# Left-edge column of the output moved for the ordinary tiles from three Pool passes to two ScalarE products and one Pool add, with the reload wait and one DVE step reordered to match

A Trainium2 kernel in raw Bass, reviewed for correctness before it was run.

## The reference

~~~python
import numpy as np
import jax
import jax.numpy as jnp
def _softmax(x, axis=-1):
    return jax.nn.softmax(x, axis=axis)
def _gelu(x):
    return jax.nn.gelu(x, approximate=True)
def _silu(x):
    return jax.nn.silu(x)
def _sigmoid(x):
    return jax.nn.sigmoid(x)
def _layernorm(x, axis=-1, eps=1e-05):
    m = jnp.mean(x, axis=axis, keepdims=True)
    v = jnp.var(x, axis=axis, keepdims=True)
    return (x - m) / jnp.sqrt(v + eps)
def _scatter_add(tgt, idx, src, axis=0):
    return tgt.at[idx].add(src)
def _segment_sum(src, seg, n):
    return jax.ops.segment_sum(src, seg, n)
kernel_name = 'mk_conv_seq_d2_conv_nchw192_r2_f984e7'
def setup_inputs(seed: int=0):
    np.random.seed(seed)
    _w = jnp.asarray
    def _rec_inputs():
        import jax
        import jax.numpy as jnp
        _gk = jax.random.key(seed)
        x = -0.0001476 + 0.9999 * jax.random.normal(jax.random.fold_in(_gk, 1), (32, 96, 56, 56), jnp.float32)
        return x
    x = _rec_inputs()
    def _L0_conv_setup():
        import jax, jax.numpy as jnp
        import numpy as np
        C = 96
        DCT = 7
        EPS = 1e-05
        LOW_X = [0, 0, 1, 1, 0, 2, 2, 1, 2, 0, 3, 4, 0, 1, 3, 0, 1, 2, 3, 4, 5, 0, 1, 2, 3, 4, 5, 6, 1, 2, 3, 4]
        LOW_Y = [0, 1, 0, 1, 2, 0, 1, 2, 2, 3, 0, 0, 4, 3, 1, 5, 4, 3, 2, 1, 0, 6, 5, 4, 3, 2, 1, 0, 6, 5, 4, 3]
        def _dct_basis():
            t = jnp.arange(DCT, dtype=jnp.float32)
            fx = jnp.array(LOW_X, dtype=jnp.float32)
            fy = jnp.array(LOW_Y, dtype=jnp.float32)
            def bf(freq):
                r = jnp.cos(jnp.pi * freq[:, None] * (t[None, :] + 0.5) / DCT) / jnp.sqrt(jnp.float32(DCT))
                return jnp.where(freq[:, None] == 0, r, r * jnp.sqrt(jnp.float32(2.0)))
            bx, by = (bf(fx), bf(fy))
            return bx[:, :, None] * by[:, None, :]
        key = jax.random.key(seed)
        ks = jax.random.split(key, 16)
        n, h, w = (32, 56, 56)
        return {'x': jax.random.normal(ks[0], (n, C, h, w), jnp.float32), 'wg1': jax.random.normal(ks[1], (32, C), jnp.float32) * (2.0 / C) ** 0.5, 'bn2_g': jax.random.uniform(ks[2], (32,), jnp.float32, 0.8, 1.2), 'bn2_b': jax.random.normal(ks[3], (32,), jnp.float32) * 0.1, 'bn2_m': jax.random.normal(ks[4], (32,), jnp.float32) * 0.1, 'bn2_v': jax.random.uniform(ks[5], (32,), jnp.float32, 0.5, 1.5), 'wg2': jax.random.normal(ks[6], (32, 32), jnp.float32) * (2.0 / 32) ** 0.5, 'bg2': jax.random.normal(ks[7], (32,), jnp.float32) * 0.1, 'beta': jax.random.uniform(ks[8], (1,), jnp.float32, 0.05, 0.25), 'w1d': jax.random.normal(ks[9], (C, C, 3), jnp.float32) * (2.0 / (3 * C)) ** 0.5, 'b1d': jax.random.normal(ks[10], (C,), jnp.float32) * 0.1, 'bn1_g': jax.random.uniform(ks[11], (C,), jnp.float32, 0.8, 1.2), 'bn1_b': jax.random.normal(ks[12], (C,), jnp.float32) * 0.1, 'bn1_m': jax.random.normal(ks[13], (C,), jnp.float32) * 0.1, 'bn1_v': jax.random.uniform(ks[14], (C,), jnp.float32, 0.5, 1.5)}
    _L0_conv_all = _L0_conv_setup()
    _L0_conv_in = {k: v for k, v in _L0_conv_all.items() if k in ('wg1', 'bn2_g', 'bn2_b', 'bn2_m', 'bn2_v', 'wg2', 'bg2', 'beta', 'w1d', 'b1d', 'bn1_g', 'bn1_b', 'bn1_m', 'bn1_v')}
    del _L0_conv_all
    def _L1_conv_setup():
        import jax, jax.numpy as jnp
        import numpy as np
        DIM = 96
        K = 3
        RED = 4
        B, H, W = (4, 128, 128)
        EPS = 1e-05
        def _make_mask():
            m = np.ones((DIM, 1, K, K), np.float32)
            m[:, :, K // 2, K // 2:] = 0.0
            m[:, :, K // 2 + 1:] = 0.0
            return jnp.asarray(m)
        MASK = _make_mask()
        key = jax.random.key(seed)
        ks = jax.random.split(key, 4)
        r = DIM // RED
        return {'x': jax.random.normal(ks[0], (B, DIM, H, W), jnp.float32), 'w1': jax.random.normal(ks[1], (r, DIM), jnp.float32) * 0.05, 'gamma': jnp.ones((r,), jnp.float32), 'beta': jnp.zeros((r,), jnp.float32), 'running_mean': jnp.zeros((r,), jnp.float32), 'running_var': jnp.ones((r,), jnp.float32), 'w2': jax.random.normal(ks[2], (DIM * K * K, r), jnp.float32) * 0.05, 'b2': jnp.zeros((DIM * K * K,), jnp.float32), 'bias': jnp.zeros((DIM,), jnp.float32)}
    _L1_conv_all = _L1_conv_setup()
    _L1_conv_in = {k: v for k, v in _L1_conv_all.items() if k in ('w1', 'gamma', 'beta', 'running_mean', 'running_var', 'w2', 'b2', 'bias')}
    del _L1_conv_all
    return {'x': x, 'L0_conv_wg1': _L0_conv_in['wg1'], 'L0_conv_bn2_g': _L0_conv_in['bn2_g'], 'L0_conv_bn2_b': _L0_conv_in['bn2_b'], 'L0_conv_bn2_m': _L0_conv_in['bn2_m'], 'L0_conv_bn2_v': _L0_conv_in['bn2_v'], 'L0_conv_wg2': _L0_conv_in['wg2'], 'L0_conv_bg2': _L0_conv_in['bg2'], 'L0_conv_beta': _L0_conv_in['beta'], 'L0_conv_w1d': _L0_conv_in['w1d'], 'L0_conv_b1d': _L0_conv_in['b1d'], 'L0_conv_bn1_g': _L0_conv_in['bn1_g'], 'L0_conv_bn1_b': _L0_conv_in['bn1_b'], 'L0_conv_bn1_m': _L0_conv_in['bn1_m'], 'L0_conv_bn1_v': _L0_conv_in['bn1_v'], 'L1_conv_w1': _L1_conv_in['w1'], 'L1_conv_gamma': _L1_conv_in['gamma'], 'L1_conv_beta': _L1_conv_in['beta'], 'L1_conv_running_mean': _L1_conv_in['running_mean'], 'L1_conv_running_var': _L1_conv_in['running_var'], 'L1_conv_w2': _L1_conv_in['w2'], 'L1_conv_b2': _L1_conv_in['b2'], 'L1_conv_bias': _L1_conv_in['bias']}
def reference(x, L0_conv_wg1, L0_conv_bn2_g, L0_conv_bn2_b, L0_conv_bn2_m, L0_conv_bn2_v, L0_conv_wg2, L0_conv_bg2, L0_conv_beta, L0_conv_w1d, L0_conv_b1d, L0_conv_bn1_g, L0_conv_bn1_b, L0_conv_bn1_m, L0_conv_bn1_v, L1_conv_w1, L1_conv_gamma, L1_conv_beta, L1_conv_running_mean, L1_conv_running_var, L1_conv_w2, L1_conv_b2, L1_conv_bias):
    import jax
    import jax.numpy as jnp
    def _L0_conv_ref(x, wg1, bn2_g, bn2_b, bn2_m, bn2_v, wg2, bg2, beta, w1d, b1d, bn1_g, bn1_b, bn1_m, bn1_v):
        import jax, jax.numpy as jnp
        import numpy as np
        C = 96
        DCT = 7
        EPS = 1e-05
        LOW_X = [0, 0, 1, 1, 0, 2, 2, 1, 2, 0, 3, 4, 0, 1, 3, 0, 1, 2, 3, 4, 5, 0, 1, 2, 3, 4, 5, 6, 1, 2, 3, 4]
        LOW_Y = [0, 1, 0, 1, 2, 0, 1, 2, 2, 3, 0, 0, 4, 3, 1, 5, 4, 3, 2, 1, 0, 6, 5, 4, 3, 2, 1, 0, 6, 5, 4, 3]
        def _dct_basis():
            t = jnp.arange(DCT, dtype=jnp.float32)
            fx = jnp.array(LOW_X, dtype=jnp.float32)
            fy = jnp.array(LOW_Y, dtype=jnp.float32)
            def bf(freq):
                r = jnp.cos(jnp.pi * freq[:, None] * (t[None, :] + 0.5) / DCT) / jnp.sqrt(jnp.float32(DCT))
                return jnp.where(freq[:, None] == 0, r, r * jnp.sqrt(jnp.float32(2.0)))
            bx, by = (bf(fx), bf(fy))
            return bx[:, :, None] * by[:, None, :]
        n, c, h, w = x.shape
        g = jnp.einsum('nchw,oc->nohw', x, wg1)
        g = (g - bn2_m[None, :, None, None]) * (bn2_g / jnp.sqrt(bn2_v + EPS))[None, :, None, None] + bn2_b[None, :, None, None]
        g = jax.nn.relu(g).mean(axis=(2, 3))
        xg = g @ wg2.T + bg2
        xg = jax.nn.relu(jnp.tanh(xg)) + beta
        xg0 = jax.lax.stop_gradient(xg[0])
        s = xg0.sum()
        p_mid = jnp.round(xg0[:31] / s * c)
        param = jnp.concatenate([jnp.zeros(1, jnp.float32), p_mid, (jnp.float32(c) - p_mid.sum())[None]])
        ch = jnp.arange(c, dtype=jnp.float32)
        basis = _dct_basis()
        filt = jnp.zeros((c, DCT, DCT), jnp.float32)
        for i in range(32):
            m = (ch >= param[i]) & (ch < param[i + 1])
            filt = jnp.where(m[:, None, None], basis[i], filt)
        xp = x.reshape(n, c, DCT, h // DCT, DCT, w // DCT).mean(axis=(3, 5))
        y = jnp.sum(xp * filt[None], axis=(2, 3))
        y = y @ w1d[:, :, 1].T + b1d
        y = (y - bn1_m) * (bn1_g / jnp.sqrt(bn1_v + EPS)) + bn1_b
        y = jax.nn.relu(y)
        return x * y[:, :, None, None] + x
    def _L1_conv_ref(x, w1, gamma, beta, running_mean, running_var, w2, b2, bias):
        import jax, jax.numpy as jnp
        import numpy as np
        DIM = 96
        K = 3
        RED = 4
        B, H, W = (4, 128, 128)
        EPS = 1e-05
        def _make_mask():
            m = np.ones((DIM, 1, K, K), np.float32)
            m[:, :, K // 2, K // 2:] = 0.0
            m[:, :, K // 2 + 1:] = 0.0
            return jnp.asarray(m)
        MASK = _make_mask()
        b, c, h, w = x.shape
        pooled = x.mean(axis=(2, 3))
        t = pooled @ w1.T
        t = gamma * (t - running_mean) * jax.lax.rsqrt(running_var + EPS) + beta
        t = jax.nn.relu(t)
        wt = t @ w2.T + b2
        wt = wt.reshape(b * DIM, 1, K, K) * jnp.tile(MASK, (b, 1, 1, 1))
        out = jax.lax.conv_general_dilated(x.reshape(1, b * c, h, w), wt, window_strides=(1, 1), padding=((1, 1), (1, 1)), feature_group_count=b * DIM, dimension_numbers=('NCHW', 'OIHW', 'NCHW'))
        out = out + jnp.tile(bias, (b,))[None, :, None, None]
        return out.reshape(b, c, h, w)
    def _gn(v, G=32, eps=1e-05):
        B_, C_, H_, W_ = v.shape
        g = v.reshape(B_, G, C_ // G, H_, W_)
        m = jnp.mean(g, axis=(2, 3, 4), keepdims=True)
        s = jnp.var(g, axis=(2, 3, 4), keepdims=True)
        return ((g - m) / jnp.sqrt(s + eps)).reshape(v.shape)
    def _ln_c(v, eps=1e-06):
        m = jnp.mean(v, axis=1, keepdims=True)
        s = jnp.var(v, axis=1, keepdims=True)
        return (v - m) / jnp.sqrt(s + eps)
    def _ln_t(v, eps=1e-05):
        m = jnp.mean(v, axis=-1, keepdims=True)
        s = jnp.var(v, axis=-1, keepdims=True)
        return (v - m) / jnp.sqrt(s + eps)
    def _to_tokens(v):
        B_, C_, H_, W_ = v.shape
        return v.reshape(B_, C_, H_ * W_).transpose(0, 2, 1)
    def _from_tokens(t, like):
        B_, C_, H_, W_ = like.shape
        return t.transpose(0, 2, 1).reshape(B_, C_, H_, W_)
    x = _L0_conv_ref(x, L0_conv_wg1, L0_conv_bn2_g, L0_conv_bn2_b, L0_conv_bn2_m, L0_conv_bn2_v, L0_conv_wg2, L0_conv_bg2, L0_conv_beta, L0_conv_w1d, L0_conv_b1d, L0_conv_bn1_g, L0_conv_bn1_b, L0_conv_bn1_m, L0_conv_bn1_v)
    x = _L1_conv_ref(x, L1_conv_w1, L1_conv_gamma, L1_conv_beta, L1_conv_running_mean, L1_conv_running_var, L1_conv_w2, L1_conv_b2, L1_conv_bias)
    return x
_drawn_inputs = setup_inputs
def setup_inputs(seed=0):
    import zlib
    import numpy as np
    out = dict(_drawn_inputs(seed))
    spreads = {'L1_conv_gamma': (1.0, 0.2),
     'L1_conv_beta': (0.0, 0.1),
     'L1_conv_running_mean': (0.0, 0.1),
     'L1_conv_running_var': (1.0, 0.6),
     'L1_conv_b2': (0.0, 0.1),
     'L1_conv_bias': (0.0, 0.1)}
    factors = {'L0_conv_wg1': 5.063,
     'L0_conv_bn2_g': 6.095,
     'L0_conv_bn2_v': 4.202,
     'L0_conv_wg2': 3.75,
     'L0_conv_bg2': 5.367,
     'L0_conv_w1d': 3.513,
     'L0_conv_bn1_g': 4.579,
     'L0_conv_bn1_v': 4.308,
     'L1_conv_w1': 3.489}
    for name, (base, spread) in spreads.items():
        noise = np.random.default_rng([zlib.crc32(name.encode()), seed]).standard_normal(out[name].shape)
        drawn = base * np.exp(spread * noise) if base else spread * noise
        out[name] = jnp.asarray(drawn.astype(out[name].dtype))
    for name, factor in factors.items():
        out[name] = (out[name] * factor).astype(out[name].dtype)
    return out
~~~

## The kernel before

This version passed the check below.

Parts that the change does not touch are left out, as marked.

~~~python
from contextlib import ExitStack
import concourse.bass as bass
from concourse import mybir
NIMG, C, H, W = 32, 96, 56, 56
HW = H * W
P = 128
QUAD = 32
PER = C // QUAD
GROUP = P // QUAD
NGROUP = NIMG // GROUP
TILES = NGROUP * PER
DCT = 7
BLK = H // DCT
CELLS = DCT * DCT
NF = 32
RED = 24
HID = 32
TAPS = 4
LEFT_UP, UP, RIGHT_UP, LEFT = 0, 1, 2, 3
EPS = 1e-05
ROUND = 12582912.0
PAD = W
BANK = 512
IN_BUFS = 9
OUT_BUFS = 4
ROWS = (27, 18, 11, 0)
TAIL_ROWS = (24, 16, 9, 7)
LAST_ROWS = (25, 16, 10, 5)
AHEAD_FOLD = 6
BANK_A, BANK_B, BANK_D, BANK_S = 0, 2, 4, 7
D_FIRST = BANK // W
D_EDGE = BANK - D_FIRST * W
AHEAD = 5
QUARTER = HW // 4
GATE_HALF = QUARTER // 2
HEAD_FOLDED = (0, 4, 3)
HEAD_PART = 5
ONCE = (4, 5)
E_GATE1 = 0
E_GATE2 = E_GATE1 + NF
E_CHAN = E_GATE2 + NF
E_GATE = E_CHAN + 5
E_HID = E_GATE + 6
E_END = E_HID + 4
N_ONES = 0
N_SHIFT = N_ONES + NF
N_TRI = N_SHIFT + 2 * NF
N_EDGE = N_TRI + NF
N_CHAN = N_EDGE + 2
N_BASIS = N_CHAN + C
N_TAP = N_BASIS + CELLS
N_END = N_TAP + TAPS * C
W_BIAS = 0
W_MIX = W_BIAS + PER
W_HIDE = W_MIX + PER * C
W_IDENT = W_HIDE + HID
W_IMAGE = W_IDENT + P
W_PICK = W_IMAGE + GROUP
W_SPREAD = W_PICK + (2 * PER - 1) * QUAD
W_END = W_SPREAD + PER * P
S_MIXED = 0
S_TOTAL = S_MIXED + GROUP
S_HIDDEN = S_TOTAL + GROUP
S_TAPS = S_HIDDEN + GROUP
S_SPREAD = S_TAPS + TAPS * GROUP
S_MASK = S_SPREAD + PER * TAPS * GROUP
S_FILT = S_MASK + GROUP
S_GATE2 = S_FILT + PER * CELLS
S_SUM = S_GATE2 + 1
S_BOUNDS = S_SUM + 1
S_LATER = S_BOUNDS + 2
S_ABOVE = S_LATER + C
S_END = S_ABOVE + C
def tail(k):
    return k >= TILES - AHEAD_FOLD
def split(k):
# ... lines 77 to 79 left out
def top_b(k):
    return split(k)[0]
def top_a(k):
    return top_b(k) + split(k)[1]
def top_p(k):
    return top_a(k) + split(k)[2]
def chunks(rows):
    return [(0, (rows + 1) // 2), ((rows + 1) // 2, rows)]
def build(nc, x, early, narrow, wide, out):
    fp32 = mybir.dt.float32
    ALU = mybir.AluOpType
    ACT = mybir.ActivationFunctionType
    AX = mybir.AxisListType
# ... lines 93 to 95 left out
    with ExitStack() as ctx:
        def sb(name, shape):
            return ctx.enter_context(nc.sbuf_tensor(name, shape, fp32))
        def sem(name):
            return ctx.enter_context(nc.semaphore(name))
# ... lines 101 to 161 left out
        banks = ctx.enter_context(nc.psum_tensor("banks", [P, 8, BANK], fp32))
        def two_banks(bank, rows):
            first = (rows + 1) // 2
            return banks[:, bank:bank + 2, :].rearrange("p b f -> p (b f)")[:, BANK - first * W:BANK + (rows - first) * W]
        def acc_a(k):
            return two_banks(BANK_A, top_p(k) - top_a(k))
        def acc_b(k):
            return two_banks(BANK_B, top_a(k) - top_b(k))
        def acc_d(k, first, end):
            return banks[:, BANK_D:BANK_S, :].rearrange("p b f -> p (b f)")[:, D_EDGE + first * W:D_EDGE + end * W]
# ... lines 172 to 184 left out
        p_above = small[0:NF, S_ABOVE:S_END]
        def grid(k):
            return xin[:, k % IN_BUFS, :].rearrange("p (r c) -> p r c", c=W)
        def result(k):
            return xout[:, k % OUT_BUFS, :].rearrange("p (r c) -> p r c", c=W)
        def above_rows(k, first, end):
            return xin[:, k % IN_BUFS, first * W:end * W]
        def part_own(k):
            n = (H - top_p(k)) * (W - 1)
            flat = halves[:, k % 2, :, :].rearrange("p a f -> p (a f)")
            return [flat[:, i * n:(i + 1) * n].rearrange("p (r c) -> p r c", c=W - 1) for i in range(2)]
        def part_scaled_of(k):
            n = (H - top_p(k)) * (W - 1)
            flat = halves[:, k % 2, :, :].rearrange("p a f -> p (a f)")
            return flat[:, 2 * n:3 * n].rearrange("p (r c) -> p r c", c=W - 1)
        def weight(k, which):
            return coef[:, k // PER % 2, k % PER, which:which + 1]
        def window(first, end, which):
            rows = slice(first + 1, end + 1) if which == LEFT else slice(first, end)
            if which == RIGHT_UP:
                return rows, slice(1, W), slice(0, W - 1)
            return rows, slice(0, W - 1), slice(1, W)
        gate_copied = sem("gate_copied")
        gate_one_in = sem("gate_one_in")
# ... lines 209 to 212 left out
        part_in = sem("part_in")
        loaded = [sem(f"loaded_{b}") for b in range(IN_BUFS)]
        stored = [sem(f"stored_{b}") for b in range(OUT_BUFS)]
        zeroed = sem("zeroed")
        gate_zeroed = sem("gate_zeroed")
# ... lines 218 to 252 left out
        spread_mm = sem("spread_mm")
        spread_done = sem("spread_done")
        coef_done = sem("coef_done")
        diag_done = sem("diag_done")
        seeded_a = sem("seeded_a")
        seeded_b = sem("seeded_b")
        seeded_d = sem("seeded_d")
        conv_a = sem("conv_a")
        conv_b = sem("conv_b")
        a_out = sem("a_out")
        b_out = sem("b_out")
        tap0_done = sem("tap0_done")
        d_half = sem("d_half")
        part_seeded = sem("part_seeded")
        part_scaled = sem("part_scaled")
        part_product = sem("part_product")
        part_step = sem("part_step")
        part_out = sem("part_out")
        tap2_done = sem("tap2_done")
        d_out = sem("d_out")
        edge_begun = sem("edge_begun")
        edge_out = sem("edge_out")
        block = ctx.enter_context(nc.Block())
        @block.sync
        def _(sp):
            sp.dma_start(early_sb[:, :], early[:, E_GATE2:E_END]).then_inc(early_in, 16)
            sp.dma_start(gate_one[:, :, :], early.rearrange("(q t) e -> q t e", t=PER)).then_inc(gate_one_in, 16)
            for j in range(GROUP):
                sp.dma_start(image0[QUAD * j:QUAD * (j + 1), :, :], x_image0[j]).then_inc(image0_in[j], 16)
            sp.dma_start(narrow_sb[:, :], narrow).then_inc(narrow_in, 16)
            def load(k, first=0, end=H):
                return sp.dma_start(xin[:, k % IN_BUFS, PAD + first * W:PAD + end * W],
                                    x_tiles[k // PER, k % PER][:, first * W:end * W])
            def store(k, first=0, end=H):
                sp.dma_start(out_tiles[k // PER, k % PER][:, first * W:end * W],
                             xout[:, k % OUT_BUFS, first * W:end * W]).then_inc(stored[k % OUT_BUFS], 16)
            load(0).then_inc(loaded[0], 16)
            load(1).then_inc(loaded[1], 16)
            load(2, 0, HEAD_PART * BLK).then_inc(part_in, 16)
            load(2, HEAD_PART * BLK, H).then_inc(loaded[2], 16)
            sp.dma_start(wide_sb[:, :], wide).then_inc(wide_in, 16)
            for k in range(PER, IN_BUFS):
                load(k).then_inc(loaded[k], 16)
            for k in range(TILES - 1):
                sp.wait_ge(b_out, k + 1)
                sp.wait_ge(edge_out, k + 1)
                if k + IN_BUFS < TILES:
                    load(k + IN_BUFS).then_inc(loaded[k % IN_BUFS], 16)
                sp.wait_ge(d_out, k + 1)
                sp.wait_ge(a_out, k + 1)
                if tail(k):
                    sp.wait_ge(part_out, k + 1 - (TILES - AHEAD_FOLD))
                store(k)
            k = TILES - 1
            sp.wait_ge(part_out, AHEAD_FOLD)
            sp.wait_ge(a_out, TILES)
            store(k, top_a(k), H)
            sp.wait_ge(d_out, TILES)
            sp.wait_ge(edge_out, TILES)
            store(k, 0, top_b(k))
            sp.wait_ge(b_out, TILES)
            store(k, top_b(k), top_a(k))
            for b in range(OUT_BUFS):
                parts = 2 if b == k % OUT_BUFS else 0
                sp.wait_ge(stored[b], 16 * (TILES // OUT_BUFS + parts))
        @block.gpsimd
        def _(pool):
            eng = nc.gpsimd
            eng.memset(gate_w[:, :, :], 0.0).then_inc(gate_zeroed, 1)
            eng.memset(expo[:, :], -0.5).then_inc(expo_set, 1)
            pool.wait_ge(expo_set, 1)
            pool.wait_ge(fold, 3)
            eng.tensor_tensor(rs_gate[:, :], b_gate[:, :], expo[:, 0:1], ALU.pow).then_inc(rsqrt_done, 1)
            eng.tensor_tensor(rs_chan[:, :], b_chan[:, :], expo[0:C, :], ALU.pow).then_inc(rsqrt_done, 1)
            eng.tensor_tensor(rs_hid[:, :], b_hid[:, :], expo[0:HID, 0:1], ALU.pow).then_inc(rsqrt_done, 1)
            def fold_once(j, end=DCT):
                cells = xin[:, j % IN_BUFS, PAD:].rearrange("p (a h f) -> p a h f", a=DCT, h=2)[:, 0:end, :, :]
                eng.tensor_tensor(halves[:, j % 2, 0:end, :], cells[:, :, 0, :], cells[:, :, 1, :],
                                  ALU.add).then_inc(once_folded, 1)
            def fold_twice(j):
                cells = halves[:, j % 2, :, :].rearrange("p a (h f) -> p a h f", h=2)
                eng.tensor_tensor(cells[:, :, 0, :], cells[:, :, 0, :], cells[:, :, 1, :],
                                  ALU.add).then_inc(twice_folded, 1)
            def fold_thrice(j):
                cells = halves[:, j % 2, :, 0:2 * W].rearrange("p a (h f) -> p a h f", h=2)
                eng.tensor_tensor(rows8[:, j % 2, :].rearrange("p (a f) -> p a f", a=DCT), cells[:, :, 0, :],
                                  cells[:, :, 1, :], ALU.add).then_inc(thrice_folded, 1)
            pool.wait_ge(loaded[1], 16)
            pool.wait_ge(counted, 1)
            fold_once(1, HEAD_FOLDED[1])
            pool.wait_ge(part_in, 16)
            fold_once(2, HEAD_FOLDED[2])
            for j in ONCE:
                pool.wait_ge(loaded[j], 16)
                pool.wait_ge(cells_done, j - 1 if j == 4 else 2)
                fold_once(j)
            def part_rows(k):
                n = k - (TILES - AHEAD_FOLD)
                top, rows = top_p(k), H - top_p(k)
                scaled = part_scaled_of(k)
                own = part_own(k)
                for product, which in enumerate((RIGHT_UP, LEFT)):
                    irows, cols, ocols = window(top, H, which)
                    each = weight(k, which).rearrange("p (r c) -> p r c", r=1).broadcast_to([P, rows, W - 1])
                    eng.tensor_tensor(own[product], grid(k)[:, irows, cols], each, ALU.mult).then_inc(part_product, 1)
                pool.wait_ge(part_seeded, n + 1)
                pool.wait_ge(part_product, 2 * n + 1)
                to = result(k)[:, top:H, 0:W - 1]
                eng.tensor_tensor(to, to, own[0], ALU.add).then_inc(part_step, 1)
                to = result(k)[:, top:H, 1:W]
                pool.wait_ge(part_product, 2 * n + 2)
                pool.wait_ge(part_step, 2 * n + 1)
                eng.tensor_tensor(to, to, own[1], ALU.add).then_inc(part_step, 1)
                pool.wait_ge(part_scaled, n + 1)
                pool.wait_ge(part_step, 2 * n + 2)
                eng.tensor_tensor(to, to, scaled, ALU.add).then_inc(part_out, 1)
            for k in range(TILES):
                pool.wait_ge(coef_done, k // PER + 1)
                pool.wait_ge(pad_zeroed, 1)
                if k >= OUT_BUFS:
                    pool.wait_ge(stored[k % OUT_BUFS], 16 * (k // OUT_BUFS))
                pool.wait_ge(loaded[k % IN_BUFS], 16 * (k // IN_BUFS + 1))
                n = top_a(k)
                rows = grid(k)[:, 0:n, 0:2]
                each = coef[:, k // PER % 2, k % PER, UP:RIGHT_UP + 1].rearrange("p (r c) -> p r c", r=1)
                eng.tensor_tensor(edges[:, 0:2, 0:n].rearrange("p c r -> p r c"), rows, each.broadcast_to([P, n, 2]),
                                  ALU.mult).then_inc(edge_begun, 1)
                pool.wait_ge(edge_begun, 2 * k + 1)
                eng.tensor_tensor(edges[:, 2, 0:n], edges[:, 0, 0:n], edges[:, 1, 0:n], ALU.add).then_inc(edge_begun, 1)
                pool.wait_ge(edge_begun, 2 * k + 2)
                eng.tensor_tensor(result(k)[:, 0:n, 0], edges[:, 2, 0:n],
                                  bias[:, k % PER:k % PER + 1].broadcast_to([P, n]), ALU.add).then_inc(edge_out, 1)
                if tail(k):
                    part_rows(k)
                j = k + AHEAD + 1
                if j < TILES:
                    pool.wait_ge(loaded[j % IN_BUFS], 16 * (j // IN_BUFS + 1))
                    pool.wait_ge(cells_done, j - 1)
                    fold_once(j)
                    pool.wait_ge(once_folded, j - 1)
                    fold_twice(j)
                    pool.wait_ge(twice_folded, j - AHEAD)
                    fold_thrice(j)
        @block.vector
        def _(dve):
            vec = nc.vector
            vec.memset(zeros[:, :], 0.0).then_inc(zeroed, 1)
            vec.memset(xin[:, :, 0:PAD], 0.0).then_inc(pad_zeroed, 1)
            dve.wait_ge(early_in, 16)
            for j in range(GROUP):
                vec.tensor_copy(gate_in[QUAD * j:QUAD * (j + 1), :], early_sb[0:NF, 0:E_HID - E_GATE2]).then_inc(gate_copied, 1)
            vec.tensor_scalar(b_chan[:, :], chan_par[:, 4:5], EPS, None, ALU.add).then_inc(fold, 1)
            vec.tensor_scalar(b_hid[:, :], hid_par[:, 3:4], EPS, None, ALU.add).then_inc(fold, 1)
            dve.wait_ge(gate_copied, GROUP)
            vec.tensor_scalar(b_gate[:, :], gate_par[:, 3:4], EPS, None, ALU.add).then_inc(fold, 1)
            dve.wait_ge(gate_zeroed, 1)
            dve.wait_ge(gate_one_in, 16)
            for j in range(GROUP):
                vec.tensor_copy(gate_w[QUAD * j:QUAD * (j + 1), :, NF * j:NF * (j + 1)],
                                gate_one[:, :, E_GATE1:E_GATE2]).then_inc(gate_placed, 1)
            dve.wait_ge(rsqrt_done, 1)
            vec.tensor_tensor(a_gate[:, :], gate_par[:, 0:1], rs_gate[:, :], ALU.mult).then_inc(fold, 1)
            dve.wait_ge(fold, 4)
            vec.tensor_tensor(b_gate[:, :], gate_par[:, 2:3], a_gate[:, :], ALU.mult).then_inc(fold, 1)
            dve.wait_ge(fold, 5)
            vec.tensor_tensor(b_gate[:, :], gate_par[:, 1:2], b_gate[:, :], ALU.subtract).then_inc(folded, 1)
            dve.wait_ge(rsqrt_done, 3)
            vec.tensor_tensor(a_chan[:, :], chan_par[:, 2:3], rs_chan[:, :], ALU.mult).then_inc(fold, 1)
            vec.tensor_tensor(b_chan[:, :], chan_par[:, 0:1], chan_par[:, 1:2], ALU.subtract).then_inc(fold, 1)
            vec.tensor_tensor(a_hid[:, :], hid_par[:, 0:1], rs_hid[:, :], ALU.mult).then_inc(fold, 1)
            dve.wait_ge(fold, 8)
            vec.tensor_tensor(b_chan[:, :], b_chan[:, :], a_chan[:, :], ALU.mult).then_inc(fold, 1)
            vec.tensor_tensor(b_hid[:, :], hid_par[:, 2:3], a_hid[:, :], ALU.mult).then_inc(fold, 1)
            dve.wait_ge(fold, 10)
            vec.tensor_tensor(b_chan[:, :], b_chan[:, :], chan_par[:, 3:4], ALU.add).then_inc(folded, 1)
            vec.tensor_tensor(b_hid[:, :], hid_par[:, 1:2], b_hid[:, :], ALU.subtract).then_inc(folded, 1)
            vec.tensor_scalar(a_hid[:, :], a_hid[:, :], 1.0 / HW, None, ALU.mult).then_inc(folded, 1)
            def cells_of(j, first=0, end=DCT):
                return stats[:, 0, j % PER, first * DCT:end * DCT].rearrange("p (a c) -> p a c", c=DCT)
            def sum_direct(j, first=0, end=DCT):
                return vec.tensor_reduce(cells_of(j, first, end),
                                         xin[:, j % IN_BUFS, PAD + first * BLK * W:PAD + end * BLK * W].rearrange(
                                             "p (a b c d) -> p a c b d", b=BLK, c=DCT, d=BLK), AX.XY, ALU.add)
            def sum_once_folded(j, folds, end=DCT):
                dve.wait_ge(once_folded, folds)
                return vec.tensor_reduce(cells_of(j, 0, end), halves[:, j % 2, 0:end, :].rearrange(
                    "p a (b c d) -> p a c b d", c=DCT, d=BLK), AX.XY, ALU.add)
            def sum_thrice_folded(j):
                dve.wait_ge(thrice_folded, j - AHEAD)
                return vec.tensor_reduce(stats[:, 0, j % PER, :], rows8[:, j % 2, :].rearrange(
                    "p (c d) -> p c d", d=BLK), AX.X, ALU.add)
            def sum_ahead(j):
                if j in ONCE:
                    sum_once_folded(j, j - 1).then_inc(cells_done, 1)
                else:
                    sum_thrice_folded(j).then_inc(cells_done, 1)
            def of_image(n):
                return p_mask.rearrange("p (a n) -> p a n", a=1).broadcast_to([P, n, GROUP])
            def weigh_cells(g):
                dve.wait_ge(cells_done, PER * (g + 1))
                vec.tensor_tensor(stats[:, 1, :, :].rearrange("p t c -> p (t c)"),
                                  stats[:, 0, :, :].rearrange("p t c -> p (t c)"), p_filt, ALU.mult).then_inc(weighed, 1)
                dve.wait_ge(weighed, g + 1)
                vec.tensor_reduce(sums[:, :], stats[:, :, :, :].rearrange("p k t c -> p (k t) c"), AX.X,
                                  ALU.add).then_inc(summed, 1)
                dve.wait_ge(summed, g + 1)
                vec.tensor_tensor(by_image[:, :, :, :].rearrange("p k t n -> p (k t) n"),
                                  sums[:, :].rearrange("p (a n) -> p a n", n=1).broadcast_to([P, 2 * PER, GROUP]),
                                  of_image(2 * PER), ALU.mult).then_inc(sums_done, 1)
            def total_step(g):
                dve.wait_ge(lift_done, g + 1)
                vec.scalar_tensor_tensor(out=total[:, :], in0=lift[:, :], scalar=1.0, in1=p_total,
                                         op0=ALU.add, op1=ALU.mult).then_inc(total_done, 1)
            def gained_step(g):
                dve.wait_ge(taps_mm, g + 1)
                vec.scalar_tensor_tensor(out=taps[:, :, :],
                                         in0=lift[:, :].rearrange("p (k n) -> p k n", k=1).broadcast_to([C, TAPS, GROUP]),
                                         scalar=1.0, in1=p_taps, op0=ALU.add, op1=ALU.mult).then_inc(gained_done, 1)
            def coef_steps(g):
                dve.wait_ge(spread_mm, g + 1)
                vec.tensor_tensor(spread[:, :, :], p_spread, image_of.rearrange("p (a n) -> p a n", a=1).broadcast_to(
                    [P, PER * TAPS, GROUP]), ALU.mult).then_inc(spread_done, 1)
                dve.wait_ge(spread_done, g + 1)
                if g > 1:
                    dve.wait_ge(edge_out, PER * (g - 1))
                vec.tensor_reduce(coef[:, g % 2, :, :].rearrange("p t k -> p (t k)"), spread[:, :, :],
                                  AX.X, ALU.add).then_inc(coef_done, 1)
            dve.wait_ge(loaded[0], 16)
            sum_direct(0, 0, 4)
            dve.wait_ge(gate_tanh, 1)
            vec.tensor_scalar(xg[:, :], gate_act[:, :], 0.0, gate_par[0:NF, 5:6], ALU.max, ALU.add).then_inc(xg_done, 1)
            sum_direct(0, 4, 5)
            dve.wait_ge(s_mm, 1)
            vec.reciprocal(inv_s[:, :], p_s).then_inc(assign, 1)
            dve.wait_ge(assign, 1)
            vec.tensor_scalar(share[:, :], xg[:, :], inv_s[:, 0:1], float(C), ALU.mult, ALU.mult).then_inc(assign, 1)
            dve.wait_ge(assign, 2)
            vec.tensor_scalar(count[:, :], share[:, :], ROUND, -ROUND, ALU.add, ALU.add).then_inc(counted, 1)
            sum_direct(0, 5, DCT).then_inc(cells_done, 1)
            dve.wait_ge(narrow_in, 16)
            dve.wait_ge(bounds_mm, 1)
            vec.tensor_tensor(bounds[:, :], p_bounds, edge, ALU.add).then_inc(assign, 1)
            dve.wait_ge(assign, 3)
            vec.tensor_scalar(p_above, chan, bounds[:, 0:1], None, ALU.is_ge).then_inc(assign, 1)
            dve.wait_ge(assign, 4)
            vec.scalar_tensor_tensor(out=hit[:, :], in0=chan, scalar=bounds[:, 1:2], in1=p_above,
                                     op0=ALU.is_lt, op1=ALU.mult).then_inc(hit_done, 1)
            dve.wait_ge(loaded[1], 16)
            sum_direct(1, HEAD_FOLDED[1], DCT)
            dve.wait_ge(later_mm, 1)
            vec.scalar_tensor_tensor(out=chosen[:, :, :].rearrange("p t q -> p (t q)"), in0=p_later, scalar=0.5,
                                     in1=hit[:, :], op0=ALU.is_lt, op1=ALU.mult).then_inc(chosen_done, 1)
            sum_once_folded(1, 1, HEAD_FOLDED[1]).then_inc(cells_done, 1)
            dve.wait_ge(part_in, 16)
            sum_direct(2, HEAD_FOLDED[2], HEAD_PART)
            dve.wait_ge(loaded[2], 16)
            sum_direct(2, HEAD_PART, DCT)
            sum_once_folded(2, 2, HEAD_FOLDED[2]).then_inc(cells_done, 1)
            dve.wait_ge(mask_set, 1)
            dve.wait_ge(filt_mm, 1)
            weigh_cells(0)
            dve.wait_ge(loaded[PER], 16)
            sum_direct(PER, 0, 3)
            total_step(0)
            sum_direct(PER, 3, 5)
            gained_step(0)
# ... lines 519 to 522 left out
            dve.wait_ge(pad_zeroed, 1)
            vec.tensor_scalar(acc_d(0, 0, top_b(0)), above_rows(0, 0, top_b(0)), weight(0, UP), bias[:, 0:1],
                              ALU.mult, ALU.add).then_inc(seeded_d, 1)
            def tap(k, which, first, end):
                irows, cols, ocols = window(first, end, which)
                if which == LEFT_UP:
                    dve.wait_ge(seeded_d, k + 1)
                elif which == RIGHT_UP:
                    dve.wait_ge(tap0_done, k + 1)
                else:
                    dve.wait_ge(tap2_done, k + 1)
                    if k >= OUT_BUFS:
                        dve.wait_ge(stored[k % OUT_BUFS], 16 * (k // OUT_BUFS))
                acc = acc_d(k, first, end).rearrange("p (r c) -> p r c", c=W)[:, :, ocols]
                to = result(k)[:, first:end, ocols] if which == LEFT else acc
                return vec.scalar_tensor_tensor(out=to, in0=grid(k)[:, irows, cols], scalar=weight(k, which),
                                                in1=acc, op0=ALU.mult, op1=ALU.add)
            def finish_mixed(k):
                irows, cols, ocols = window(top_b(k), top_a(k), LEFT)
                dve.wait_ge(conv_b, k + 1)
                if k >= OUT_BUFS:
                    dve.wait_ge(stored[k % OUT_BUFS], 16 * (k // OUT_BUFS))
                vec.scalar_tensor_tensor(out=result(k)[:, top_b(k):top_a(k), ocols], in0=grid(k)[:, irows, cols],
                                         scalar=weight(k, LEFT), in1=acc_b(k).rearrange("p (r c) -> p r c", c=W)[:, :, ocols],
                                         op0=ALU.mult, op1=ALU.add).then_inc(b_out, 1)
            for k in range(TILES):
                g, t = k // PER, k % PER
                ahead = g + 1 < NGROUP
                if k > 0:
                    finish_mixed(k - 1)
                tap(k, LEFT_UP, 0, top_b(k)).then_inc(tap0_done, 1)
                if k == 0:
                    sum_ahead(AHEAD - 1)
                if t == 1 and ahead:
                    total_step(g + 1)
                if t == 2 and ahead:
                    gained_step(g + 1)
                tap(k, RIGHT_UP, 0, top_b(k)).then_inc(tap2_done, 1)
                if t == 2 and ahead:
                    coef_steps(g + 1)
                if tail(k + 1):
                    tap(k, LEFT, 0, D_FIRST).then_inc(d_half, 1)
                    tap(k, LEFT, D_FIRST, top_b(k)).then_inc(d_out, 1)
                else:
                    tap(k, LEFT, 0, top_b(k)).then_inc(d_out, 1)
                if k + AHEAD < TILES:
                    sum_ahead(k + AHEAD)
                if t == 0 and ahead:
                    weigh_cells(g + 1)
            finish_mixed(TILES - 1)
        @block.scalar
        def _(act):
            sca = nc.scalar
            act.wait_ge(zeroed, 1)
            sca.activation(gate_act[:, :], zeros[0:NF, 0:1], ACT.Tanh)
            act.wait_ge(folded, 1)
            act.wait_ge(gate_mm, 1)
            sca.activation(gate_out, gate_out, ACT.Relu, bias=b_gate[:, :], scale=a_gate[:, :],
                           accum_out=gate_sum[:, :]).then_inc(gate_relu, 1)
            act.wait_ge(gate2_mm, 1)
            sca.activation(gate_act[:, :], p_gate2, ACT.Tanh, bias=gate_par[0:NF, 4:5],
                           scale=1.0 / HW).then_inc(gate_tanh, 1)
            act.wait_ge(chosen_done, 1)
            sca.activation(chosen_rows[:, :, :, :],
                           chosen[:, :, :].rearrange("p t (j q) -> p t j q", j=1).broadcast_to([NF, PER, GROUP, QUAD]),
                           ACT.Copy).then_inc(rows_chosen, 1)
            act.wait_ge(wide_in, 16)
            act.wait_ge(filt_mm, 1)
            sca.activation(p_mask, image_of, ACT.Copy).then_inc(mask_set, 1)
            def lift_relu(g):
                act.wait_ge(total_mm, g + 1)
                sca.activation(lift[:, :], p_mixed, ACT.Relu, bias=b_chan[:, :],
                               scale=a_chan[:, :]).then_inc(lift_done, 1)
            def hidden_relu(g):
                act.wait_ge(hidden_mm, g + 1)
                sca.activation(hidden[:, :], p_hidden, ACT.Relu, bias=b_hid[:, :],
                               scale=a_hid[:, :]).then_inc(hidden_done, 1)
            def diagonals(k):
                act.wait_ge(coef_done, k // PER + 1)
                for which in (LEFT_UP, RIGHT_UP, LEFT):
                    ins = sca.activation(diag[:, k % 2, which, :], ident, ACT.Copy, scale=weight(k, which))
                ins.then_inc(diag_done, 1)
            def seed(k, acc, first, end):
                act.wait_ge(loaded[k % IN_BUFS], 16 * (k // IN_BUFS + 1))
                return sca.activation(acc, above_rows(k, first, end), ACT.Identity, bias=bias[:, k % PER:k % PER + 1],
                                      scale=weight(k, UP))
            def seed_a(k):
                if k > 0:
                    act.wait_ge(a_out, k)
                seed(k, acc_a(k), top_a(k), top_p(k)).then_inc(seeded_a, 1)
            def seed_b(k):
                if k > 0:
                    act.wait_ge(b_out, k)
                seed(k, acc_b(k), top_b(k), top_a(k)).then_inc(seeded_b, 1)
            def seed_d(k):
                if tail(k):
                    act.wait_ge(d_half, k - (TILES - AHEAD_FOLD) + 1)
                    seed(k, acc_d(k, 0, D_FIRST), 0, D_FIRST)
                    act.wait_ge(d_out, k)
                    seed(k, acc_d(k, D_FIRST, top_b(k)), D_FIRST, top_b(k)).then_inc(seeded_d, 1)
                    return
                act.wait_ge(d_out, k)
                seed(k, acc_d(k, 0, top_b(k)), 0, top_b(k)).then_inc(seeded_d, 1)
            def part(k):
                n = k - (TILES - AHEAD_FOLD)
                act.wait_ge(stored[k % OUT_BUFS], 16 * (k // OUT_BUFS))
                seed(k, xout[:, k % OUT_BUFS, top_p(k) * W:], top_p(k), H).then_inc(part_seeded, 1)
                act.wait_ge(thrice_folded, TILES - AHEAD_FOLD)
                if n >= 2:
                    act.wait_ge(part_out, n - 1)
                irows, cols, ocols = window(top_p(k), H, LEFT_UP)
                sca.activation(part_scaled_of(k), grid(k)[:, irows, cols], ACT.Copy,
                               scale=weight(k, LEFT_UP)).then_inc(part_scaled, 1)
            def finish_array(k):
                act.wait_ge(conv_a, k + 1)
                if k >= OUT_BUFS:
                    act.wait_ge(stored[k % OUT_BUFS], 16 * (k // OUT_BUFS))
                sca.activation(xout[:, k % OUT_BUFS, top_a(k) * W:top_p(k) * W], acc_a(k), ACT.Copy).then_inc(a_out, 1)
            act.wait_ge(folded, 4)
            lift_relu(0)
            hidden_relu(0)
            act.wait_ge(pad_zeroed, 1)
            diagonals(0)
            seed_a(0)
            for k in range(TILES):
                g, t = k // PER, k % PER
                seed_b(k)
                if tail(k):
                    part(k)
                if t == 1 and g + 1 < NGROUP:
                    lift_relu(g + 1)
                finish_array(k)
                if t == 1 and g + 1 < NGROUP:
                    hidden_relu(g + 1)
                if k + 1 < TILES:
                    diagonals(k + 1)
                    seed_a(k + 1)
                    seed_d(k + 1)
        @block.tensor
        def _(pe):
            mm = nc.tensor.matmul
            def warm(products, columns=GATE_HALF):
                for _ in range(products):
                    mm(banks[:, BANK_D, 0:columns], zeros[:, 0:P], zeros[:, 0:columns], start=True, stop=True)
            pe.wait_ge(zeroed, 1)
            for b in range(BANK_B, BANK_D):
                mm(banks[:, b, :], zeros[:, 0:P], zeros[:, :], start=True, stop=True)
            warm(1)
            pe.wait_ge(gate_placed, GROUP)
            for j in range(GROUP):
                pe.wait_ge(image0_in[j], 16)
# ... lines 674 to 716 left out
            def add_tap(k, acc, top, first, end, which):
                irows, cols, ocols = window(top + first, top + end, which)
                to = acc.rearrange("p (r c) -> p r c", c=W)[:, first:end, ocols]
                return mm(to, diag[:, k % 2, which, :], grid(k)[:, irows, cols],
                          start=False, stop=(which == LEFT), skip_group_check=True)
            def array_taps(k, chunk):
                for which in (LEFT_UP, RIGHT_UP, LEFT):
                    ins = add_tap(k, acc_a(k), top_a(k), *chunks(top_p(k) - top_a(k))[chunk], which)
                return ins
            def mixed_taps(k, chunk):
                for which in (LEFT_UP, RIGHT_UP):
                    ins = add_tap(k, acc_b(k), top_b(k), *chunks(top_a(k) - top_b(k))[chunk], which)
                return ins
            warm(2)
# ... lines 731 to 734 left out
            spread_taps(0)
            for k in range(TILES):
                g, t = k // PER, k % PER
                ahead = g + 1 < NGROUP
                pe.wait_ge(diag_done, k + 1)
                pe.wait_ge(seeded_a, k + 1)
                array_taps(k, 0)
                if t == 1 and ahead:
                    mix(g + 1)
                array_taps(k, 1).then_inc(conv_a, 1)
                pe.wait_ge(seeded_b, k + 1)
                if t == 2 and ahead:
                    spread_taps(g + 1)
                mixed_taps(k, 0)
                if t == 1 and ahead:
                    hide(g + 1)
                mixed_taps(k, 1).then_inc(conv_b, 1)
                if t == 1 and ahead:
                    make_taps(g + 1)
def constants():
# ... lines 755 to 784 left out
def kernel(x, L0_conv_wg1, L0_conv_bn2_g, L0_conv_bn2_b, L0_conv_bn2_m, L0_conv_bn2_v, L0_conv_wg2,
# ... lines 786 to 810 left out
    wide[:, W_BIAS:W_MIX] = np.tile(a(L1_conv_bias).reshape(QUAD, PER), (GROUP, 1))
    wide[:, W_MIX:W_HIDE] = np.tile(mix, (GROUP, 1))
# ... lines 813 to 816 left out
    args = [nc.dram_tensor(name, v.shape, mybir.dt.float32, kind="ExternalInput").ap() for name, v in arrays.items()]
    out = nc.dram_tensor("out", (NIMG, C, H, W), mybir.dt.float32, kind="ExternalOutput").ap()
# ... lines 819 to 822 left out
~~~

## The change

Output column 0 of each ordinary tile needs two taps and a bias, which Pool used to compute in three chained passes. ScalarE now writes the scaled and biased first product straight into the result and the second product into a two-slot `edges` buffer, and Pool does a single add after its folds. The last six tiles keep the full Pool version, because ScalarE is busy there with `part`. Input buffers can be reloaded once `edge_scaled` shows that ScalarE has read them, and `total_step` moves behind the second DVE tap so that it waits less for ScalarE.

~~~diff
--- before.py
+++ after.py
@@ -270,8 +270,9 @@
         part_out = sem("part_out")
         tap2_done = sem("tap2_done")
         d_out = sem("d_out")
         edge_begun = sem("edge_begun")
+        edge_scaled = sem("edge_scaled")
         edge_out = sem("edge_out")
         block = ctx.enter_context(nc.Block())
         @block.sync
         def _(sp):
@@ -294,11 +295,12 @@
             for k in range(PER, IN_BUFS):
                 load(k).then_inc(loaded[k], 16)
             for k in range(TILES - 1):
                 sp.wait_ge(b_out, k + 1)
+                if k + IN_BUFS < TILES:
+                    sp.wait_ge(edge_scaled, 2 * k + 2)
+                    load(k + IN_BUFS).then_inc(loaded[k % IN_BUFS], 16)
                 sp.wait_ge(edge_out, k + 1)
-                if k + IN_BUFS < TILES:
-                    load(k + IN_BUFS).then_inc(loaded[k % IN_BUFS], 16)
                 sp.wait_ge(d_out, k + 1)
                 sp.wait_ge(a_out, k + 1)
                 if tail(k):
                     sp.wait_ge(part_out, k + 1 - (TILES - AHEAD_FOLD))
@@ -365,25 +367,32 @@
                 eng.tensor_tensor(to, to, own[1], ALU.add).then_inc(part_step, 1)
                 pool.wait_ge(part_scaled, n + 1)
                 pool.wait_ge(part_step, 2 * n + 2)
                 eng.tensor_tensor(to, to, scaled, ALU.add).then_inc(part_out, 1)
-            for k in range(TILES):
+            def edge_rows(k):
                 pool.wait_ge(coef_done, k // PER + 1)
                 pool.wait_ge(pad_zeroed, 1)
-                if k >= OUT_BUFS:
-                    pool.wait_ge(stored[k % OUT_BUFS], 16 * (k // OUT_BUFS))
+                pool.wait_ge(stored[k % OUT_BUFS], 16 * (k // OUT_BUFS))
                 pool.wait_ge(loaded[k % IN_BUFS], 16 * (k // IN_BUFS + 1))
+                m = top_a(k)
+                n = k - (TILES - AHEAD_FOLD)
+                rows = grid(k)[:, 0:m, 0:2]
+                each = coef[:, k // PER % 2, k % PER, UP:RIGHT_UP + 1].rearrange("p (r c) -> p r c", r=1)
+                eng.tensor_tensor(edges[:, 0:2, 0:m].rearrange("p c r -> p r c"), rows, each.broadcast_to([P, m, 2]),
+                                  ALU.mult).then_inc(edge_begun, 1)
+                pool.wait_ge(edge_begun, 2 * n + 1)
+                eng.tensor_tensor(edges[:, 2, 0:m], edges[:, 0, 0:m], edges[:, 1, 0:m], ALU.add).then_inc(edge_begun, 1)
+                pool.wait_ge(edge_begun, 2 * n + 2)
+                eng.tensor_tensor(result(k)[:, 0:m, 0], edges[:, 2, 0:m],
+                                  bias[:, k % PER:k % PER + 1].broadcast_to([P, m]), ALU.add).then_inc(edge_out, 1)
+            def edge_sum(k):
                 n = top_a(k)
-                rows = grid(k)[:, 0:n, 0:2]
-                each = coef[:, k // PER % 2, k % PER, UP:RIGHT_UP + 1].rearrange("p (r c) -> p r c", r=1)
-                eng.tensor_tensor(edges[:, 0:2, 0:n].rearrange("p c r -> p r c"), rows, each.broadcast_to([P, n, 2]),
-                                  ALU.mult).then_inc(edge_begun, 1)
-                pool.wait_ge(edge_begun, 2 * k + 1)
-                eng.tensor_tensor(edges[:, 2, 0:n], edges[:, 0, 0:n], edges[:, 1, 0:n], ALU.add).then_inc(edge_begun, 1)
-                pool.wait_ge(edge_begun, 2 * k + 2)
-                eng.tensor_tensor(result(k)[:, 0:n, 0], edges[:, 2, 0:n],
-                                  bias[:, k % PER:k % PER + 1].broadcast_to([P, n]), ALU.add).then_inc(edge_out, 1)
+                pool.wait_ge(edge_scaled, 2 * k + 2)
+                eng.tensor_tensor(result(k)[:, 0:n, 0], result(k)[:, 0:n, 0], edges[:, k % 2, 0:n],
+                                  ALU.add).then_inc(edge_out, 1)
+            for k in range(TILES):
                 if tail(k):
+                    edge_rows(k)
                     part_rows(k)
                 j = k + AHEAD + 1
                 if j < TILES:
                     pool.wait_ge(loaded[j % IN_BUFS], 16 * (j // IN_BUFS + 1))
@@ -392,8 +401,10 @@
                     pool.wait_ge(once_folded, j - 1)
                     fold_twice(j)
                     pool.wait_ge(twice_folded, j - AHEAD)
                     fold_thrice(j)
+                if not tail(k):
+                    edge_sum(k)
         @block.vector
         def _(dve):
             vec = nc.vector
             vec.memset(zeros[:, :], 0.0).then_inc(zeroed, 1)
@@ -552,13 +563,13 @@
                     finish_mixed(k - 1)
                 tap(k, LEFT_UP, 0, top_b(k)).then_inc(tap0_done, 1)
                 if k == 0:
                     sum_ahead(AHEAD - 1)
-                if t == 1 and ahead:
-                    total_step(g + 1)
                 if t == 2 and ahead:
                     gained_step(g + 1)
                 tap(k, RIGHT_UP, 0, top_b(k)).then_inc(tap2_done, 1)
+                if t == 1 and ahead:
+                    total_step(g + 1)
                 if t == 2 and ahead:
                     coef_steps(g + 1)
                 if tail(k + 1):
                     tap(k, LEFT, 0, D_FIRST).then_inc(d_half, 1)
@@ -605,8 +616,18 @@
             def seed(k, acc, first, end):
                 act.wait_ge(loaded[k % IN_BUFS], 16 * (k // IN_BUFS + 1))
                 return sca.activation(acc, above_rows(k, first, end), ACT.Identity, bias=bias[:, k % PER:k % PER + 1],
                                       scale=weight(k, UP))
+            def edge_products(k):
+                n = top_a(k)
+                if k >= OUT_BUFS:
+                    act.wait_ge(stored[k % OUT_BUFS], 16 * (k // OUT_BUFS))
+                sca.activation(result(k)[:, 0:n, 0], grid(k)[:, 0:n, 0], ACT.Identity,
+                               bias=bias[:, k % PER:k % PER + 1], scale=weight(k, UP)).then_inc(edge_scaled, 1)
+                if k >= 2:
+                    act.wait_ge(edge_out, k - 1)
+                sca.activation(edges[:, k % 2, 0:n], grid(k)[:, 0:n, 1], ACT.Copy,
+                               scale=weight(k, RIGHT_UP)).then_inc(edge_scaled, 1)
             def seed_a(k):
                 if k > 0:
                     act.wait_ge(a_out, k)
                 seed(k, acc_a(k), top_a(k), top_p(k)).then_inc(seeded_a, 1)
@@ -648,8 +669,10 @@
                 g, t = k // PER, k % PER
                 seed_b(k)
                 if tail(k):
                     part(k)
+                else:
+                    edge_products(k)
                 if t == 1 and g + 1 < NGROUP:
                     lift_relu(g + 1)
                 finish_array(k)
                 if t == 1 and g + 1 < NGROUP:
~~~

## The check

The check is the build for the chip, then a run in the instruction-level simulator with its race detector on. The run must end, and the outputs must be finite and agree with the reference within bounds. The ways it can end:

A. it passes
B. a data race: two accesses to the same memory (SBUF, PSUM or DRAM) that nothing orders, a PSUM bank conflict among them
C. a semaphore race: a wait that different increments can meet, or an increment or clear that is not ordered with a wait and can change what the wait sees
D. deadlock or hang: instructions wait on each other for ever, whether the build finds the cycle, the simulator stops, or the run times out
E. NaN or inf turns up in an output or on the way
F. wrong values: finite, but they differ from the reference by more than the check allows
G. a read of memory that was never written or still holds another tile's data, or an access out of bounds
H. the build refuses the kernel: no space, an operand or instruction that the hardware rules do not allow, or a check of the builder such as low-precision accumulation
I. the chip stops the program with an error

## The review, before the run

The sizes are TILES = 24, PER = 3, IN_BUFS = 9 and OUT_BUFS = 4. `tail(k)` holds from k = 18.

**Counts.** `edge_scaled` rises by two per tile for k = 0..17, in ScalarE order, to 36.
- SP waits for `2 * k + 2` only where k < 15, so at most 30. Pool's last wait is 36.
- `edge_out` rises once per tile in order: `edge_sum` for 0..17, then `edge_rows` for 18..23.
- `edge_begun` now starts at tile 18, and the waits use `n = k - 18`, giving 1 and 2 first. This matches.

**Input reload.** `load(k + 9)` no longer waits for `edge_out`.
- ScalarE's new reads of `grid(k)` finish before `edge_scaled` reaches 2k+2.
- DVE and PE reads are covered by `b_out`, since `finish_mixed(k)` follows the taps and waits for `conv_b`.
- Pool's `fold_once(k)` used to be covered by `edge_out` as well. It is still covered, because the DVE sum of that tile waited for `once_folded` or `thrice_folded` before `b_out`.
- Tiles 18 and up, which Pool still reads directly, are never overwritten.

**Result buffer.** ScalarE waits `stored[k % OUT_BUFS]` before writing column 0. Pool adds after both products, and the store waits for `edge_out`. DVE writes columns 1..55, and `finish_array` writes rows from `top_a` on, so nothing overlaps.

**`edges` slots.** ScalarE reuses slot k%2 after `act.wait_ge(edge_out, k - 1)`, which means `edge_sum(k - 2)` is done.

**Handover at 17→18.** This place deserves the least trust. `edge_rows(18)` writes `edges[:, 0:2, 0:m]` right after `edge_sum(17)` read slot 1, and no wait names that read.
- Its waits on `coef_done`, `stored` and `loaded` do not reach back to it either.
- Both instructions are on Pool over the same partitions. Each Q7 core serves its own 16 partitions and finishes its share before starting the next instruction, as the Trainium skill's GPSIMD Engine Reference states. The earlier read therefore precedes the later write.
- It is a write after a read, not a read of fresh data. Only a detector that demands a semaphore even for that would object.
- Slot 0, read by `edge_sum(16)`, is closed by the fold waits of trip 17.

**`coef` reuse.** `coef_steps(g)` waits for `edge_out` at `PER * (g - 1)`. That now implies the ScalarE products of the group two back, because `edge_sum` waited for them. `edge_products(k)` is itself behind the `coef_done` wait in `diagonals(k)`, and `seed_b(k)` has waited for `loaded`.

**Pool without its old waits.** Trip 0 starts folding tile 6 without `coef_done`. `halves` slot 0 is free once `cells_done` reaches 5, which includes tile 4. Slot 1 is guarded the same way for tile 7.

**Deadlock.**
- ScalarE trip k waits for store k-4 and `edge_sum(k - 2)`.
- That add sits behind the folds of tile k+4, which need `cells_done` at k+3. DVE trip k-3 supplies this.
- Apart from the `total_step` of a t = 1 trip, DVE trip k-3 needs ScalarE only up to the seeds of that tile.
- `total_step` in trip t = 1 waits for `lift_relu` of the same ScalarE trip, which needs nothing later from DVE.
- `part(18)` needs the fold of tile 23 in Pool trip 17, after `edge_sum(16)`. ScalarE has already fed that add.
- No cycle appears.

**PSUM.** The new ScalarE instructions touch only SBUF. The bank 7 chain of mix, lift, total, hide, hidden and taps stays serial after the move of `total_step`.

**Operands and numerics.** The activations read `[P, n]` strided fp32 views; their `[P, 1]` scale and bias are forms already used in `seed` and `diagonals`. Apart from rounding, only the order of adding the bias changes.

Chances: A 0.72, B 0.17, C 0.02, D 0.04, E 0.01, F 0.02, G 0.01, H 0.01, I 0.00.
Forecast: A

## The result

The version failed with a data race.

~~~text
RaceCondition: Single-core race (core 0)
WRITE(edges) without proper synchronization with prior op READ(edges) which is Pool instruction #86, but this WRITE is only synchronized with Pool instructions through #84.
Prior Instruction I-413 :  PL TensorTensor wait:S[edge_scaled]>=36 out=[dt.float32@xout_set+3136:[[12544, 128], [56, 45]]] in=[dt.float32@xout_set+3136:[[12544, 128], [56, 45]], dt.float32@edges_set+56:[[168, 128], [1, 45]]] op=AluOpType.add  update:S[edge_out]++1
Current Instruction I-418 :  PL TensorTensor wait:S[loaded_0]>=48 out=[dt.float32@edges_set:[[168, 128], [1, 40], [56, 2]]] in=[dt.float32@xin_set:[[28728, 128], [56, 40], [1, 2]], dt.float32@coef_set+1:[[24, 128], [0, 40], [1, 2]]] op=AluOpType.mult  update:S[edge_begun]++1
~~~

## The repair

A later version passed the same check. Against the failing version:

~~~diff
--- before.py
+++ after.py
@@ -364,18 +364,19 @@
                 to = result(k)[:, top:H, 1:W]
                 pool.wait_ge(part_product, 2 * n + 2)
                 pool.wait_ge(part_step, 2 * n + 1)
                 eng.tensor_tensor(to, to, own[1], ALU.add).then_inc(part_step, 1)
                 pool.wait_ge(part_scaled, n + 1)
                 pool.wait_ge(part_step, 2 * n + 2)
                 eng.tensor_tensor(to, to, scaled, ALU.add).then_inc(part_out, 1)
             def edge_rows(k):
                 pool.wait_ge(coef_done, k // PER + 1)
+                pool.wait_ge(edge_out, k)
                 pool.wait_ge(pad_zeroed, 1)
                 pool.wait_ge(stored[k % OUT_BUFS], 16 * (k // OUT_BUFS))
                 pool.wait_ge(loaded[k % IN_BUFS], 16 * (k // IN_BUFS + 1))
                 m = top_a(k)
                 n = k - (TILES - AHEAD_FOLD)
                 rows = grid(k)[:, 0:m, 0:2]
                 each = coef[:, k // PER % 2, k % PER, UP:RIGHT_UP + 1].rearrange("p (r c) -> p r c", r=1)
                 eng.tensor_tensor(edges[:, 0:2, 0:m].rearrange("p c r -> p r c"), rows, each.broadcast_to([P, m, 2]),
                                   ALU.mult).then_inc(edge_begun, 1)
~~~

## Why

**The two instructions.** I-413 waits `S[edge_scaled]>=36`. In `edge_sum` the wait is `2 * k + 2`, so k = 17. It reads `edges_set+56` for 45 elements, which is slot 17 % 2 = 1 with `top_a(17)` = 27 + 18 rows.

I-418 waits `S[loaded_0]>=48`. In `edge_rows` that is `16 * (k // IN_BUFS + 1)` on slot `k % IN_BUFS`, so k = 18. It writes `[1, 40], [56, 2]`: 40 elements (24 + 16) in slot 0 and 40 in slot 1. The write covers elements 56 to 95, and the read covers 56 to 100.

**What orders them.** Both run on Pool, read first. No semaphore wait joins them. `edge_sum(17)` signals `edge_out`, but `edge_rows(18)` did not wait for it. The waits it did have reach less far:
- `coef_done` at 7 is raised by `coef_steps(6)`, which waited for `edge_out` at 15.
- `stored[2]` at 64 means the store of tile 14, which waited for `edge_out` at 15.
- `loaded[0]` at 48 is the load issued in SP trip 9.

**The numbers 84 and 86.** Pool trip 17 issues `fold_once(23)`, `fold_twice(23)`, `fold_thrice(23)` and `edge_sum(17)`. Taking the last as #86, #84 is `fold_twice(23)`. `fold_thrice(23)` waited for exactly that, with `pool.wait_ge(twice_folded, j - AHEAD)` at 18. Pool had therefore observed its own work through #84 and nothing later. This also explains why slot 0 is not reported: `edge_sum(16)` lies before the folds of trip 17.

**Why the earlier version passed.** There the slots 0 and 1 were read by the second of three Pool instructions, and the third waited for that read with `pool.wait_ge(edge_begun, 2 * k + 2)`. The next trip's write was covered. The change gave ordinary tiles a single Pool read whose `edge_out` no Pool line waited for, and placed it after the folds at the end of the trip. Between ordinary tiles the next writer is ScalarE, which has `act.wait_ge(edge_out, k - 1)`. Only at the handover from 17 to 18 does the writer become Pool.

**The repair.** It is one line: `pool.wait_ge(edge_out, k)` in `edge_rows`. At k = 18 it asks for 18 increments. These are the 18 `edge_sum` calls of trips 0 to 17, so I-413 has completed before I-418 starts. All 18 precede the wait in Pool's own order, so it adds no cycle.

For k = 19 to 23 the same wait asks for the previous `edge_rows`. There `edges` was already covered, because `part_rows` of the previous trip ends behind `pool.wait_ge(part_step, 2 * n + 2)`, and the instruction that satisfies it comes after the last `edges` read. The line does its needed work once.

It is a true ordering and not a suppressed report. It is the whole difference to the passing version, so the new reload wait, the ScalarE products and the moved `total_step` needed no change to pass.

**Not settled.** Counting the printed Pool tensor instructions gives 81 for `edge_sum(17)`, not 86. Only the distance of two is reproduced, and the tool's base for the count is not shown. Placing `edge_sum` before the folds would probably also have covered the read through their waits; not run.

## On a chip

Probably only the checker objects, since both instructions cover the same 128 partitions. The Trainium skill's GPSIMD Engine Reference says that each core serves its own 16 partitions and starts the next instruction once its share of the last is finished, and its stale-byte warning concerns reads of what a different core wrote. No chip run is shown, and the page does not treat a write after a read directly.

## The review in hindsight

The review found the exact place, "Handover at 17→18", the slot, both instructions and the missing wait: "no wait names that read". It then chose A.

The step that went wrong is letting "The earlier read therefore precedes the later write." decide the forecast. It closed the suspicion with an argument about hardware order, while the check is the simulator with its race detector. The next point, "Only a detector that demands a semaphore even for that would object", named the deciding condition and left it open. The assumption was that program order on one engine satisfies the detector for a write after a read.

The code gave no line that closed the suspicion. It showed that `edge_out` is raised by `edge_sum` and waited for by ScalarE, SP and DVE, but by no Pool line before `edge_rows(18)`. The version before the change had covered the same reuse through `pool.wait_ge(edge_begun, 2 * k + 2)`, so a wait had been lost, and that should have outweighed the argument from the cores.

The remaining checks agree with the evidence: the repaired version passed with no other line changed.

## What to carry to other kernels

When part of a loop moves a buffer's writer to another engine while the remaining trips keep it on the old one, check the first trip after the switch separately: the reader may be guarded only against the new writer. In direct Bass code under this race detector, do not count on Pool's program order alone where two Pool instructions touch the same bytes and at least one writes them: look for a semaphore wait that reaches the first, or an explicit drain between them, even for a write after a read. When a chain of instructions is shortened, list the reuses that its inner waits covered, and find for each the wait that covers it now.
